# A change to a kernel

A Trainium2 kernel in raw Bass. Each change is traced through the code before it is run; then its result is given, and at the end why.

## The inputs

The reference program's inputs, by name, type and shape:

~~~text
L0_attn_x: float32 [8, 512, 128]
L0_attn_W_qkv: float32 [128, 384]
L0_attn_b_qkv: float32 [384]
L0_attn_W_out: float32 [128, 128]
L0_attn_b_out: float32 [128]
L0_ffn_gate_w: float32 [8, 128]
L0_ffn_w1: float32 [8, 512, 128]
L0_ffn_w2: float32 [8, 128, 512]
L0_ffn_w3: float32 [8, 512, 128]
L0_c: float32 [8, 128]
L0_wmod: float32 [128, 768]
~~~

## The kernel

This version passes the check below. Parts that the changes do not touch are left out, as marked.

~~~python
import concourse.bass as bass
from concourse import mybir
from contextlib import ExitStack
F32 = mybir.dt.float32
F32R = mybir.dt.float32r
BF16 = mybir.dt.bfloat16
I32, U32 = mybir.dt.int32, mybir.dt.uint32
ALU = mybir.AluOpType
ACT = mybir.ActivationFunctionType
AX = mybir.AxisListType
NB, L, D = 8, 512, 128
H, DK = 16, 8
T = NB * L
TB = L // 128
NT = T // 128
G, HG = 4, 4
# ... lines 17 to 23 left out
S_ROW = HG * DK
SLOTS_K = S_ROW // DK
MAX_ROW = (SLOTS_K - 1) * DK
CONSTS, CONST_COLS = {}, 0
for _name, _cols in (("wout", D), ("gate_T", E), ("number", 128), ("before", 128), ("multiple", NT), ("partition", 1), ("bias_v", 1),
                     ("spare_row", NS), ("rank", NT * E)):
    CONSTS[_name] = (CONST_COLS, _cols)
    CONST_COLS += _cols
def clamp_gate(nc, dve, step, gate, sign, mag):
    step(nc.vector.tensor_scalar(sign, gate, 0.0, 2.0, ALU.is_ge, ALU.mult))
    step(nc.vector.tensor_scalar(mag, gate, -1.0, None, ALU.mult))
    step(nc.vector.tensor_tensor(mag, mag, gate, ALU.max))
    step(nc.vector.tensor_scalar(mag, mag, 0.25, None, ALU.max))
    step(nc.vector.scalar_tensor_tensor(gate, sign, -1.0, mag, ALU.add, ALU.mult))
def newton_rstd(nc, step, root, var, half):
    step(nc.vector.reciprocal(root, root))
    step(nc.vector.tensor_tensor(half, root, root, ALU.mult))
    step(nc.vector.tensor_tensor(half, half, var, ALU.mult))
    step(nc.vector.tensor_scalar(half, half, -0.5, 1.5, ALU.mult, ALU.add))
    step(nc.vector.tensor_tensor(root, root, half, ALU.mult))
def qkv_phase(nc, io, keep):
    ctx = ExitStack()
    with ctx:
        sb = lambda n, s, d=F32: ctx.enter_context(nc.sbuf_tensor("a_" + n, s, d))
        sem = lambda n: ctx.enter_context(nc.semaphore("a_" + n))
        ps = [ctx.enter_context(nc.psum_tensor(f"a_ps{i}", [128, 512], F32)) for i in range(8)]
        trans_ps, q_ps, k_ps, v_ps = ps[0:2], ps[2:4], ps[4:6], ps[6:8]
# ... lines 51 to 57 stand in the diff
        mean_var = sb("mean_var", [128, NT, 2])
        var, root, half = sb("var", [128, NT]), sb("root", [128, NT]), sb("half", [128, NT])
        hT = sb("hT", [128, 2, L])
        wqkv, wmod = sb("wqkv", [128, 3 * D]), sb("wmod", [128, 6 * D])
        c_T = sb("c_T", [128, NB])
        bias_qk = sb("bias_qk", [128, 2])
        sign, mag = sb("sign", [128, NB]), sb("mag", [128, NB])
        x_in = [sem(f"x_in{i}") for i in range(NB // 2)]
        w_in, c_in = sem("w_in"), sem("c_in")
        silu_done, mod_done, mod_copied = sem("silu_done"), sem("mod_done"), sem("mod_copied")
        chain = sem("dve_chain")
        stats_done, var_done, root_done, norm_done = sem("stats_done"), sem("var_done"), sem("root_done"), sem("norm_done")
        aggr_done, v_copied = sem("aggr_done"), sem("v_copied")
# ... lines 71 to 95 stand in the diff
                tiles = slice(2 * TB * i, 2 * TB * (i + 1))
                sp.dma_start(x[:, tiles, :], io["x"][:, tiles, :]).then_inc(x_in[i], 16)
            def store(packs, b, slot, rows):
                place = packs[128 * G * b:128 * G * (b + 1), :].rearrange("(h s d) n -> h s d n", s=SLOTS_K, d=DK)
                sp.dma_start(place[:, slot, :, :], rows).then_inc(packed, 16)
            for b in range(NB):
                cols = slice(b * L, (b + 1) * L)
                sp.wait_ge(hi_done, 2 * b + 2)
                store(io["q_packs"], b, 0, q_hi[:, cols])
                store(io["q_packs"], b, 1, q_hi[:, cols])
                store(io["k_packs"], b, 0, k_hi[:, cols])
                store(io["k_packs"], b, 2, k_hi[:, cols])
                sp.wait_ge(lo_done, b + 1)
                store(io["q_packs"], b, 2, q_lo[:, cols])
                store(io["q_packs"], b, 3, q_lo[:, cols])
                store(io["k_packs"], b, 1, k_lo[:, cols])
                if b == 0:
                    sp.wait_ge(unit_rows_done, 1)
                store(io["k_packs"], b, 3, unit_rows[:])
            sp.wait_ge(packed, 16 * 8 * NB)
        @block.scalar
        def _(act):
            act.dma_start(c_T[:], io["c_T"]).then_inc(c_in, 16)
# ... lines 119 to 121 left out
            act.dma_start(ident[:], io["ident"]).then_inc(w_in, 16)
            act.wait_ge(c_in, 32)
            nc.scalar.activation(csil[:], c_T[:], ACT.Silu).then_inc(silu_done, 1)
            def square_root(i):
                tiles = slice(2 * TB * i, 2 * TB * (i + 1))
                act.wait_ge(var_done, i + 1)
                nc.scalar.activation(root[:, tiles], var[:, tiles], ACT.Sqrt).then_inc(root_done, 1)
            square_root(0)
            act.wait_ge(mod_copied, 1)
            act.wait_ge(w_in, 48)
            def modulate(b):
                act.wait_ge(trans_done, b + 1)
                if b >= 2:
                    act.wait_ge(v_done, b - 1)
                nc.scalar.activation(hT[:, b % 2, :], trans_ps[b % 2][:], ACT.Identity,
                                     bias=mod[:, SA, b:b + 1], scale=mod[:, CA, b:b + 1]).then_inc(hT_done, 1)
            modulate(0)
            modulate(1)
            square_root(1)
            for b in range(NB):
                par, cols = b % 2, slice(b * L, (b + 1) * L)
                act.wait_ge(q_done, b + 1)
                nc.scalar.activation(q_hi[:, cols].bitcast(F32R), q_ps[par][:], ACT.Identity,
                                     bias=bias_qk[:, 0:1]).then_inc(hi_done, 1)
                act.wait_ge(k_done, b + 1)
                nc.scalar.activation(k_hi[:, cols].bitcast(F32R), k_ps[par][:], ACT.Identity,
                                     bias=bias_qk[:, 1:2]).then_inc(hi_done, 1)
                if b in (1, 3):
# ... lines 150 to 157 stand in the diff
        @block.vector
        def _(dve):
            n = [0]
            def step(ins):
                n[0] += 1
                ins.then_inc(chain, 1)
                dve.wait_ge(chain, n[0])
            def statistics(i):
                tiles = slice(2 * TB * i, 2 * TB * (i + 1))
                dve.wait_ge(x_in[i], 16)
                if i:
                    dve.wait_ge(aggr_done, i)
                for t in range(2 * TB):
                    last = nc.vector.bn_stats(stats[:, t, :], x[:, 2 * TB * i + t, :])
                last.then_inc(stats_done, 1)
                dve.wait_ge(stats_done, i + 1)
                for t in range(2 * TB):
                    last = nc.vector.bn_aggr(mean_var[:, 2 * TB * i + t, :], stats[:, t, :])
                last.then_inc(aggr_done, 1)
                dve.wait_ge(aggr_done, i + 1)
                nc.vector.tensor_scalar(var[:, tiles], mean_var[:, tiles, 1], EPS, None, ALU.add).then_inc(var_done, 1)
            def inverse_root(i):
                tiles = slice(2 * TB * i, 2 * TB * (i + 1))
                dve.wait_ge(root_done, i + 1)
                newton_rstd(nc, step, root[:, tiles], var[:, tiles], half[:, tiles])
            def normalize(b):
                if b >= 2:
                    dve.wait_ge(trans_done, b - 1)
                for t in range(TB):
                    at = b * TB + t
                    last = nc.vector.tensor_scalar(norm[:, b % 2, t, :], x[:, at, :], mean_var[:, at, 0:1], root[:, at:at + 1],
                                                   ALU.subtract, ALU.mult)
                last.then_inc(norm_done, 1)
            def batch(b):
                par, cols = b % 2, slice(b * L, (b + 1) * L)
                dve.wait_ge(hi_done, 2 * b + 1)
                nc.vector.scalar_tensor_tensor(q_lo[:, cols].bitcast(F32R), q_ps[par][:], bias_qk[:, 0:1],
                                               q_hi[:, cols], ALU.add, ALU.subtract)
                dve.wait_ge(hi_done, 2 * b + 2)
                nc.vector.scalar_tensor_tensor(k_lo[:, cols].bitcast(F32R), k_ps[par][:], bias_qk[:, 1:2],
                                               k_hi[:, cols], ALU.add, ALU.subtract).then_inc(lo_done, 1)
# ... lines 199 to 211 left out
            nc.vector.reduce_sum(first_row[:], ident[:, 0:128:DK], AX.X).then_inc(first_row_done, 1)
# ... lines 213 to 222 left out
        def _(pe):
# ... lines 224 to 230 left out
            def transpose_batch(b, par, first):
# ... lines 232 to 234 left out
                for t in range(TB):
                    last = nc.tensor.transpose(trans_ps[par][:, t * 128:(t + 1) * 128],
                                               norm[:, par, t, :], ident[:])
# ... lines 238 to 243 left out
                nc.tensor.matmul(q_ps[par][:], wqkv[:, 0:D], hT[:, par, :], start=True, stop=True).then_inc(q_done, 1)
                nc.tensor.matmul(k_ps[par][:], wqkv[:, D:2 * D], hT[:, par, :], start=True, stop=True).then_inc(k_done, 1)
                for t in range(TB):
                    last = nc.tensor.matmul(v_ps[par][:, t * D:(t + 1) * D], hT[:, par, t * 128:(t + 1) * 128],
                                            wqkv[:, 2 * D:3 * D], start=True, stop=True)
                last.then_inc(v_done, 1)
            transpose_batch(0, 0, True)
            transpose_batch(1, 1, True)
            for b in range(2):
                project_batch(b, b, True)
                transpose_batch(b + 2, b, False)
            with pe.Fori(1, NB // 2 - 1) as pair:
                for par in range(2):
                    project_batch(pair * 2 + par, par, False)
                    transpose_batch(pair * 2 + 2 + par, par, False)
            for b in range(NB - 2, NB):
                project_batch(b, b % 2, False)
FILLS = [f for a in (0, 2) for f in (
    [(a, 3, 0)], [(a, 2, 0), (a, 0, 384)],
    [(a + 1, 3, 0)], [(a + 1, 2, 0), (a + 1, 0, 384)],
    [(a, 1, 0), (a + 1, 1, 256)])]
NF = len(FILLS)
# ... lines 266 to 295 stand in the diff
        masked, v_done, pv_done, o_copied = sem("masked"), sem("v_done"), sem("pv_done"), sem("o_copied")
        block = ctx.enter_context(nc.Block())
        U = NB * G
        PRO_FILLS = 2 * NF
        def batches(eng, slot):
            for g in range(G):
                slot(0, g, g)
            with eng.Fori(1, NB - 1) as b:
                for g in range(G):
                    slot(b, g, b * G + g)
            for g in range(G):
                slot(NB - 1, g, (NB - 1) * G + g)
        def ahead(u, n):
            return not isinstance(u, int) or u + n < U
        def first(u, n):
            return isinstance(u, int) and u < n
        def where(b, g, n):
# ... lines 313 to 318 stand in the diff
            return (PRO_FILLS + 1 + par * (NF + 1) + 1 + f) % 2
        def bank_of_transpose(par):
            return (PRO_FILLS + 1 + par * (NF + 1)) % 2
        @block.sync
# ... lines 323 to 344 stand in the diff
                    sp.wait_ge(o_copied, u)
                    send_sums(*where(b, g, -1), u - 1)
                if isinstance(u, int) and u == (NB - 1) * G:
                    for par in range(2):
                        sp.wait_ge(sums_out[par], 16 * (u // 2))
                    sp.dma_start(den[0:96, :], sums.rearrange("(h r) n -> h r n", r=32)[0:96, DK, :]).then_inc(den_in, 16)
                if isinstance(u, int) and u == U - 1:
                    sp.wait_ge(den_done, 1)
                    sp.dma_start(io["recips"][0:96, :], den[0:96, :]).then_inc(recip_out, 16)
            batches(sp, slot)
            sp.wait_ge(recip_out, 16)
            sp.wait_ge(o_copied, U)
# ... lines 357 to 373 stand in the diff
                        last = nc.vector.reduce_max(row_max[:, par, 1, parts[0][0]:parts[0][0] + 2],
                                                    bank[:].rearrange("p (j n) -> p j n", j=2), AX.X)
                    else:
                        for j, i, c in parts:
                            last = nc.vector.reduce_max(row_max[:, par, i, j:j + 1],
# ... lines 379 to 412 stand in the diff
                for i in range(TB):
                    last = nc.tensor.transpose(max_ps[bank][0:HG, i * 128:(i + 1) * 128], row_max[:, par, i, :], ident[:])
                last.then_inc(max_T_done, 1)
# ... lines 416 to 436 stand in the diff
                    pe.wait_ge(masked, u * 10 + 10)
                    pe.wait_ge(v_done, u + 1)
                    if not first(u, 1):
                        pe.wait_ge(o_copied, u)
                for j in range(HG):
                    if kt == 2:
                        c, n = 2048 + 256 * (j % 2), 256
                    else:
                        c, n = KEY_COLS[kt][0] + 1024 * (j % 2), KEY_COLS[kt][1]
                    last = nc.tensor.matmul(o_ps[32 * j:32 * j + 32, L - n:L], v_aug[:, par, kt, j, :],
                                            probs[:, par, j // 2, c:c + n], start=(kt == 0), stop=(kt == TB - 1))
                if kt == TB - 1:
                    last.then_inc(pv_done, 1)
            for f in range(NF):
                fill(0, 0, 0, f)
            transpose_max(0, 0, NF % 2)
            for f in range(NF):
                fill(0, 1, 1, f)
            def slot(b, g, u):
                par = g % 2
                fills = list(range(NF)) if ahead(u, 2) else []
                def next_fill():
                    if fills:
                        fill(*where(b, g, 2), u + 2, fills.pop(0))
                for part in SLOT_ORDER:
# ... lines 462 to 464 left out
                    elif kind == "t" and ahead(u, 1):
# ... lines 466 to 472 left out
            for kt in range(TB):
                weigh(U - 1, 1, kt)
        @block.scalar
        def _(act):
            scale = DK ** -0.5
            def negate_max(v, par, bank):
                act.wait_ge(max_T_done, v + 1)
                nc.scalar.activation(neg_max[:, par, :].bitcast(F32R), max_ps[bank][0:HG, :], ACT.Copy,
                                     scale=-1.0).then_inc(neg_done, 1)
            def augment(b, g, u):
                if not first(u, 2):
                    act.wait_ge(pv_done, u - 1)
                nc.scalar.activation(v_aug[:, g % 2, :, :, 0:DK],
                                     v_all[:, bass.ds(b * TB, TB), S_ROW * g:S_ROW * (g + 1)]
                                     .rearrange("p t (j d) -> p t j d", d=DK), ACT.Copy).then_inc(v_done, 1)
            def exps(b, g, u, pair, between=lambda: None):
# ... lines 489 to 491 left out
                for j in (0, 1):
                    act.wait_ge(ab_done, u * HG + 2 * pair + j + 1)
                    nc.scalar.activation(probs[:, par, pair, 1024 * j:1024 * (j + 1)], ab_ps[:, 1024 * j:1024 * (j + 1)],
# ... lines 495 to 498 left out
                nc.scalar.activation(probs[:, par, pair, 2048:PAIR], c_ps[:], ACT.Exp, scale=scale).then_inc(exp_c, 1)
            def copy_sums(b, g, u):
                act.wait_ge(pv_done, u + 1)
                if not first(u, 2):
                    act.wait_ge(sums_out[g % 2], uses(b, g) * 16 - 16)
                nc.scalar.activation(out_T[:, g % 2, :], o_ps[:], ACT.Copy).then_inc(o_copied, 1)
            negate_max(0, 0, NF % 2)
            def slot(b, g, u):
                def next_maxima():
                    if ahead(u, 1):
                        negate_max(u + 1, 1 - g % 2, bank_of_transpose(g % 2))
                exps(b, g, u, 0, next_maxima)
                if not first(u, 1):
                    copy_sums(*where(b, g, -1), u - 1)
# ... lines 513 to 515 left out
            copy_sums(NB - 1, G - 1, U - 1)
        @block.gpsimd
        def _(pool):
# ... lines 519 to 522 left out
            def mask(b, g, u, pair):
                for j in (0, 1):
                    p = probs[:, g % 2, pair, 1024 * j:1024 * (j + 1)]
                    pool.wait_ge(exp_ab, u * HG + 2 * pair + j + 1)
# ... lines 527 to 536 left out
def route_phase(nc, io, keep):
    ctx = ExitStack()
    with ctx:
        sb = lambda n, s, d=F32: ctx.enter_context(nc.sbuf_tensor("c_" + n, s, d))
        sem = lambda n: ctx.enter_context(nc.semaphore("c_" + n))
        ps = [ctx.enter_context(nc.psum_tensor(f"c_ps{i}", [128, 512], F32)) for i in range(8)]
        proj_ps, trans_ps, gate_ps, slot_ps, inv_ps = ps[0:2], ps[2:4], ps[4:6], ps[6], ps[7]
        mod, ident, x1, parts, w13_hi, w13_lo, w2 = (keep[n] for n in ("mod", "ident", "x1", "parts", "w13_hi", "w13_lo", "w2"))
        P_SB, P_CB, P_GB = range(3)
        pv, recip = sb("pv", [128, T]), sb("recip", [128, T])
        attn = sb("attn", [128, 2, L])
        den = keep["den"]
# ... lines 549 to 556 left out
        norm, hT = sb("norm", [128, 2, TB, D]), sb("hT", [128, 2, L])
# ... lines 558 to 560 left out
        number_bf, before, ones = sb("number_bf", [128, 128], BF16), sb("before", [128, 128], BF16), sb("ones", [128, 128], BF16)
# ... lines 562 to 585 left out
        hi_done, lo_done = sem("hi_done"), sem("lo_done")
        diff_done, exp_done = sem("diff_done"), sem("exp_done")
        zeroed, chosen_done, within_done = sem("zeroed"), sem("chosen_done"), sem("within_done")
# ... lines 589 to 592 left out
        sums, recips = io["sums"], io["recips"]
# ... lines 594 to 596 left out
        def weight_piece(piece):
            half_of, kind = slice(E // 2 * (piece // 4), E // 2 * (piece // 4 + 1)), piece % 4
# ... lines 599 to 601 left out
        def raw_piece(piece):
            half_of, kind = slice(E // 2 * (piece // 4), E // 2 * (piece // 4 + 1)), piece % 4
# ... lines 604 to 612 left out
        def _(sp):
            heads = sums.rearrange("(h r) n -> h r n", r=32)
            late = slice(H * EARLY, NB * H)
            def load_x(i):
                sp.dma_start(x1[:, NT // 2 * i:NT // 2 * (i + 1), :], io["x"][:, NT // 2 * i:NT // 2 * (i + 1), :]).then_inc(x_in[i], 16)
            def load_pv(b):
                sp.dma_start(pv[:, L * b:L * (b + 1)], heads[H * b:H * (b + 1), 0:DK, :]).then_inc(sums_in[b], 16)
            def load_recip(b):
                sp.dma_start(recip[:, L * b:L * (b + 1)],
                             recips[H * b:H * (b + 1), None, :].broadcast_to([H, DK, L])).then_inc(sums_in[b], 16)
            for b in range(EARLY):
                load_pv(b)
                load_recip(b)
                if b == 0:
                    load_x(0)
                    for par in range(2):
                        sp.wait_ge(keep["sums_out"][par], 16 * (NB * G // 2))
                    sp.dma_start(den[late, :], heads[late, DK, :]).then_inc(den_in, 16)
# ... lines 631 to 635 left out
            sp.dma_start(recips[late, :], den[late, :]).then_inc(recip_out, 16)
# ... lines 637 to 647 left out
        def _(act):
            act.dma_start(consts[:], io["consts"]).then_inc(w_in, 16)
            act.dma_start(bias_out[:], io["bias_out"].partition_broadcast(128)).then_inc(w_in, 16)
            for part in range(3):
                act.wait_ge(parts_ps_done, part + 2)
                for i in range(2):
                    nc.scalar.activation(parts[:, part, 4 * i:4 * i + 4, :].rearrange("p b c -> p (b c)"), ps[2 + 2 * part + i][:],
                                         ACT.Copy).then_inc(parts_done, 1)
            def copy_hT(b):
# ... lines 657 to 659 left out
                nc.scalar.activation(hT[:, b % 2, :], trans_ps[b % 2][:], ACT.Copy).then_inc(hT_done, 1)
            def copy_logits(b):
                act.wait_ge(gate_done, b + 1)
                nc.scalar.activation(logits[:, TB * b:TB * (b + 1), :].rearrange("p t e -> p (t e)"),
                                     gate_ps[b % 2][:, 0:TB * E], ACT.Copy).then_inc(logits_done, 1)
            def high_parts(piece):
                parts_of = weight_piece(piece)
                act.wait_ge(raw_in[piece], 16 * len(parts_of))
                for hi, lo in parts_of:
                    last = nc.scalar.activation(hi, lo.bitcast(F32), ACT.Copy)
                last.then_inc(hi_done, 1)
# ... lines 671 to 684 left out
            nc.scalar.activation(number_wide, number[:, :, None].broadcast_to([128, 128, 16]), ACT.Copy).then_inc(wide_done, 1)
            for piece in (6, 7):
                high_parts(piece)
            for k in range(2):
                act.wait_ge(hot_done, k + 1)
                nc.scalar.activation(hot[k][:, :, 1, :], hot[k][:, :, 2, :], ACT.Copy, scale=partition).then_inc(by_part_done, 1)
# ... lines 691 to 694 left out
        def _(pool):
            for a in (*scan, *base, ones):
                last = nc.gpsimd.memset(a[:], 1.0 if a is ones else 0.0)
            last.then_inc(zeroed, 1)
            def normalize_attention(b):
# ... lines 700 to 702 left out
                cols = slice(L * b, L * (b + 1))
                nc.gpsimd.tensor_tensor(attn[:, b % 2, :], pv[:, cols], recip[:, cols], ALU.mult).then_inc(attn_done, 1)
            def add_bias(b):
                pool.wait_ge(x_in[b // 4], 16)
                tiles = slice(TB * b, TB * (b + 1))
# ... lines 708 to 715 left out
            for piece in range(8):
                pool.wait_ge(hi_done, piece + 1)
                for hi, lo in weight_piece(piece):
                    nc.gpsimd.tensor_tensor(lo, lo.bitcast(F32), hi.bitcast(F32), ALU.subtract).then_inc(lo_done, 1)
            for k in range(2):
                pool.wait_ge(hot_done, k + 1)
                nc.gpsimd.tensor_tensor(hot[k][:, :, 0, :], hot[k][:, :, 2, :],
                                        number_bf[:, NT * k:NT * (k + 1), None].broadcast_to([128, NT, NS]),
                                        ALU.mult).then_inc(by_place_done, 1)
        @block.tensor
        def _(pe):
            for n, part in enumerate((GA, SB_, CB, GB)):
# ... lines 728 to 732 left out
                for b in range(NB):
                    last = nc.tensor.matmul(ps[2 * n + b // 4][:, b % 4 * D:(b % 4 + 1) * D],
                                            mod[:, part, b:b + 1].broadcast_to([128, 128]), ident[:], start=True, stop=True)
# ... lines 736 to 739 left out
            def project(b, par, first):
# ... lines 741 to 743 left out
                for t in range(TB):
                    last = nc.tensor.matmul(proj_ps[par][:, t * D:(t + 1) * D], attn[:, par, t * 128:(t + 1) * 128],
                                            wout_ga[:, bass.ds(b, 1), :].rearrange("p a c -> p (a c)"),
                                            start=True, stop=True)
                last.then_inc(proj_done, 1)
            def transpose_batch(b, par, first):
# ... lines 750 to 752 left out
                for t in range(TB):
                    last = nc.tensor.transpose(trans_ps[par][:, t * 128:(t + 1) * 128],
                                               h[:, TB * b + t, :], ident[:])
# ... lines 756 to 764 left out
            def pairs(stages):
# ... lines 766 to 768 left out
                with pe.Fori(1, NB // 2) as pair:
# ... lines 770 to 791 left out
        def _(dve):
# ... lines 793 to 802 left out
            for factor, product, done in ((wout, wout_ga, wout_ga_done), (bias_out[:], ga_bias, ga_bias_done)):
                for i in range(2):
                    nc.vector.tensor_tensor(product[:, 4 * i:4 * i + 4, :], ps[i][:].rearrange("p (b c) -> p b c", c=D),
                                            factor[:, None, :].broadcast_to([128, 4, D]), ALU.mult).then_inc(done, 1)
            nc.vector.tensor_copy(number_bf[:], number)
            nc.vector.tensor_copy(before[:], before_f)
            def residual(b):
                tiles = slice(TB * b, TB * (b + 1))
# ... lines 811 to 822 left out
            def variance(i):
                half_of = slice(NT // 2 * i, NT // 2 * (i + 1))
                dve.wait_ge(aggr_done, NB // 2 * (i + 1))
                nc.vector.tensor_scalar(var[:, half_of], mean_var[:, half_of, 1], EPS, None, ALU.add).then_inc(var_done, 1)
            def inverse_root(i):
                half_of = slice(NT // 2 * i, NT // 2 * (i + 1))
                dve.wait_ge(root_done, i + 1)
                newton_rstd(nc, step, root[:, half_of], var[:, half_of], half[:, half_of])
            def second_norm(b):
                for t in range(TB):
                    at = TB * b + t
                    last = nc.vector.scalar_tensor_tensor(norm[:, b % 2, t, :], x1[:, at, :], mean_var[:, at, 0:1],
                                                          parts[:, P_CB, b, :], ALU.subtract, ALU.mult)
                step(last)
                for t in range(TB):
                    at = TB * b + t
                    last = nc.vector.scalar_tensor_tensor(h[:, at, :], norm[:, b % 2, t, :], root[:, at:at + 1],
                                                          parts[:, P_SB, b, :], ALU.mult, ALU.add)
                last.then_inc(h_done, 1)
            for b in range(4):
                residual(b)
                if b == 1:
                    late = slice(H * EARLY, NB * H)
                    dve.wait_ge(den_in, 16)
                    nc.vector.reciprocal(den[late, :], den[late, :]).then_inc(den_done, 1)
# ... lines 848 to 865 left out
            def first_of(hot, values, m):
                step(nc.vector.reduce_max(m, values, AX.X))
                step(tt(tmp[:], values, wide(m), ALU.is_equal))
                step(tt(tmp[:], tmp[:], rank, ALU.mult))
# ... lines 870 to 872 left out
            step(nc.vector.scalar_tensor_tensor(tmp2[:], one_hot[0][:], -3e38, logits[:], ALU.mult, ALU.add))
# ... lines 874 to 876 left out
            dve.wait_ge(zeroed, 1)
# ... lines 878 to 880 left out
            at = 0
            for k in range(5):
                step(tt(tiles_of(1 - at, 0), tiles_of(at, 0), tiles_of(at, 1 << k), ALU.add))
                at = 1 - at
            counts = scan[at][:, PAD + NT - 1, :]
# ... lines 886 to 891 left out
            place = scan[1 - at][:, PAD:PAD + NT, :]
            step(tt(place, slot_ps[:, 0:NT * E].rearrange("p (t e) -> p t e", e=E), tiles_of(at, 1), ALU.add))
            step(nc.vector.scalar_tensor_tensor(place, first_tile[:, None, :].broadcast_to([128, NT, E]), 128.0, place, ALU.mult, ALU.add))
            for k in range(2):
                step(tt(tmp[:], one_hot[k][:], place, ALU.mult))
# ... lines 897 to 929 left out
            step(nc.vector.scalar_tensor_tensor(ident_row[:], place_no, 128.0, part_no, ALU.mult, ALU.add))
            step(ts(place_no, ident_row[:], float(T), -float(T), ALU.is_ge, ALU.mult))
            step(tt(keep["src"][:], ident_row[:], place_no, ALU.add))
            step(ts(used, used, -1.0, 1.0, ALU.mult, ALU.add))
            step(tt(used, used, spare_row[:], ALU.mult))
            step(tt(keep["dst"][:], ident_row[:], used, ALU.add))
def expert_phase(nc, io, keep, out):
    ctx = ExitStack()
    with ctx:
        sb = lambda n, s, d=F32: ctx.enter_context(nc.sbuf_tensor("d_" + n, s, d))
        sem = lambda n: ctx.enter_context(nc.semaphore("d_" + n))
        ps = [ctx.enter_context(nc.psum_tensor(f"d_ps{i}", [128, 512], F32)) for i in range(8)]
        gate_ps, up_ps, y_ps, hT_ps, gT_ps = ps[0:2], ps[2:4], ps[4:6], ps[6], ps[7]
        ident, x1, parts, w13_hi, w13_lo, w2 = (keep[n] for n in ("ident", "x1", "parts", "w13_hi", "w13_lo", "w2"))
# ... lines 944 to 975 left out
        def tiles(eng, step):
            for n in range(BODY):
                step(Tile(0, n))
            with eng.Fori(1, NS // BODY - 1) as body:
# ... lines 980 to 984 left out
        y_view = io["y_rows"][0:2 * T, :].rearrange("(k t p) c -> p k t c", k=2, p=128)
# ... lines 986 to 998 left out
        def _(pool):
            def gather(n):
                place = n % RING
                pool.indirect_dma_start(h[:, place, :], None, io["h_rows"],
                                        bass.IndirectOffsetOnAxis(ap=src[:, n:n + 1], axis=0)).then_inc(h_in[place], 16)
            def scatter(n):
                place = n % RING
                pool.wait_ge(y_done, n + 1)
                pool.indirect_dma_start(io["y_rows"], bass.IndirectOffsetOnAxis(ap=dst[:, n:n + 1], axis=0),
# ... lines 1008 to 1018 left out
            for b in range(NB):
                pool.wait_ge(sum_done, b + 1)
                now = y_both[:, 0, TB * b:TB * (b + 1), :]
                nc.gpsimd.tensor_tensor(now, now, parts[:, P_GB, b:b + 1, :].broadcast_to([128, TB, D]), ALU.mult).then_inc(gated, 1)
        @block.tensor
        def _(pe):
            def transpose_h(i):
# ... lines 1026 to 1028 left out
                nc.tensor.transpose(hT_ps[:, 0:128], h[:, i.place, :], ident[:]).then_inc(hT_done, 1)
            def up(i, e):
# ... lines 1031 to 1033 left out
                weights = lambda w: w[:, bass.ds(e, 1), :].rearrange("p a n -> p (a n)")
                hi, lo = h_hi[:, i.par, :], h_lo[:, i.par, :]
                for w, (acc, done) in enumerate(((gate_ps, gate_done), (up_ps, up_done))):
# ... lines 1037 to 1039 left out
            def transpose_g(i):
# ... lines 1041 to 1043 left out
                for fb in range(FB):
                    last = nc.tensor.transpose(gT_ps[:, fb * 128:(fb + 1) * 128], g[:, i.par, fb * 128:(fb + 1) * 128], ident[:])
                last.then_inc(gT_done, 1)
            def down(i, e):
# ... lines 1048 to 1050 left out
                for fb in range(FB):
                    both = w2[fb][:, bass.ds(e, 1), :].rearrange("p a n -> p (a n)")
                    high = w2[fb][:, bass.ds(e, 1), 0:D].rearrange("p a n -> p (a n)")
# ... lines 1054 to 1059 left out
            def expert(i):
                return pe.value_load(expert_of[0:1, bass.ds(i.n, 1)], min_val=0, max_val=E - 1)
# ... lines 1062 to 1083 left out
        def _(act):
            def high_h(i):
# ... lines 1086 to 1088 left out
                nc.scalar.activation(h_hi[:, i.par, :], hT_ps[:, 0:128], ACT.Copy).then_inc(h_hi_done, 1)
# ... lines 1090 to 1094 left out
            def high_g(i):
# ... lines 1096 to 1098 left out
                nc.scalar.activation(g_hi[:, i.par, :, :].rearrange("p a c -> p (a c)"), gT_ps[:], ACT.Copy).then_inc(g_hi_done, 1)
            def low_y(i):
# ... lines 1101 to 1103 left out
                nc.scalar.activation(y_low[:, i.par, :], y_ps[i.par][:, D:2 * D], ACT.Copy).then_inc(y_low_done, 1)
            nc.scalar.activation(table_only[:], keep["den"][:, 0:1], ACT.Silu)
# ... lines 1106 to 1119 left out
            for b in range(NB):
                if b % 2 == 0:
                    act.wait_ge(both_in[b // 2], 32)
                for t in range(TB * b, TB * (b + 1)):
                    last = nc.scalar.activation(y_both[:, 0, t, :], y_both[:, 0, t, :], ACT.Copy, scale=route_w[:, 0, t:t + 1])
                last.then_inc(first_done, 1)
        @block.vector
        def _(dve):
# ... lines 1128 to 1133 left out
            def multiply(i):
# ... lines 1135 to 1138 left out
                nc.vector.tensor_tensor(g[:, i.par, :], silu[:, i.par, :], up_ps[i.par][:], ALU.mult).then_inc(g_done, 1)
# ... lines 1140 to 1173 left out
            step(nc.vector.scalar_tensor_tensor(tmp2[:], logits[:], -1.0, logits[:], ALU.mult, ALU.max))
            for i in range(2):
                step(tt(tmp[:], tmp2[:], wide(top[i]), ALU.max))
                step(nc.vector.reciprocal(tmp[:], tmp[:]))
                step(nc.vector.scalar_tensor_tensor(tmp[:], diff[i][:], -1.0, tmp[:], ALU.mult, ALU.mult))
# ... lines 1179 to 1181 left out
                step(ts(tmp[:], tmp[:], -1.0, 1.0, ALU.mult, ALU.add))
                step(tt(tmp[:], tmp[:], expd[i][:], ALU.mult))
# ... lines 1184 to 1186 left out
            def weigh(b):
                dve.wait_ge(first_done, b + 1)
                for t in range(TB * b, TB * (b + 1)):
                    last = nc.vector.scalar_tensor_tensor(y_both[:, 0, t, :], y_both[:, 1, t, :], route_w[:, 1, t:t + 1],
                                                          y_both[:, 0, t, :], ALU.mult, ALU.add)
                last.then_inc(sum_done, 1)
            def residual(b):
                dve.wait_ge(gated, b + 1)
                now = slice(TB * b, TB * (b + 1))
                nc.vector.tensor_tensor(x1[:, now, :], x1[:, now, :], y_both[:, 0, now, :], ALU.add).then_inc(out_done, 1)
            weigh(0)
            for b in range(1, NB):
                weigh(b)
                residual(b - 1)
            residual(NB - 1)
def build(nc, io, out):
    io["sums"] = nc.dram_tensor("sums", (NB * G * 128, L), F32, kind="Internal").ap()
    io["q_packs"] = nc.dram_tensor("q_packs", (NB * G * 128, L), F32, kind="Internal").ap()
    io["k_packs"] = nc.dram_tensor("k_packs", (NB * G * 128, L), F32, kind="Internal").ap()
    io["recips"] = nc.dram_tensor("recips", (NB * H, L), F32, kind="Internal").ap()
    io["h_rows"] = nc.dram_tensor("h_rows", (T, D), F32, kind="Internal").ap()
    io["y_rows"] = nc.dram_tensor("y_rows", (2 * T + SLOTS, D), F32, kind="Internal").ap()
    ctx = ExitStack()
    with ctx:
        sb = lambda n, s, d=F32: ctx.enter_context(nc.sbuf_tensor(n, s, d))
        keep = dict(mod=sb("mod", [128, 6, NB]), ident=sb("ident", [128, 128]), den=sb("den", [128, L]),
                    out_T=sb("out_T", [128, 2, L]), sums_out=[ctx.enter_context(nc.semaphore(f"sums_out{i}")) for i in range(2)])
        with ExitStack() as attn:
# ... lines 1215 to 1227 stand in the diff
            attention_phase(nc, io, keep)
            if io.get("stop") == 2:
                return
        keep.update(x1=sb("x1", [128, NT, D]), parts=sb("parts", [128, 3, NB, D]),
                    w13_hi=[sb(f"w{w}_hi", [128, E, FF], F32R) for w in (1, 3)], w13_lo=[sb(f"w{w}_lo", [128, E, FF], F32R) for w in (1, 3)],
                    w2=[sb(f"w2_{fb}", [128, E, 2 * D], F32R) for fb in range(FB)],
                    src=sb("src", [128, NS], U32), dst=sb("dst", [128, NS], U32), expert_of=sb("expert_of", [1, NS], I32),
                    route_w=sb("route_w", [128, 2, NT]))
        keep.update(logits=sb("logits", [128, NT, E]), tmp=sb("tmp", [128, NT, E]), tmp2=sb("tmp2", [128, NT, E]), pick=sb("pick", [128, NT]))
        keep.update({n: [sb(f"{n}{i}", [128, NT, E]) for i in range(2)] for n in ("one_hot", "diff", "expd")},
                    top=[sb(f"top{i}", [128, NT]) for i in range(2)])
        route_phase(nc, io, keep)
        if io.get("stop") == 3:
            return
        expert_phase(nc, io, keep, out)
def layouts(inputs):
    import numpy as np
    a = {k: np.asarray(v) for k, v in inputs.items()}
    rows = lambda m: np.ascontiguousarray(m.reshape(NT, 128, D).transpose(1, 0, 2))
    head_of = (np.arange(128) % S_ROW) // DK
    arrays = {
        "x": np.ascontiguousarray(a["L0_attn_x"]).reshape(T, D),
        "c_T": np.ascontiguousarray(a["L0_c"].T),
        "wmod": a["L0_wmod"],
        "wqkv": a["L0_attn_W_qkv"],
        "bias_qk": np.ascontiguousarray(a["L0_attn_b_qkv"][0:2 * D].reshape(2, D).T),
# ... lines 1254 to 1257 left out
        "ident": np.eye(128, dtype=np.float32),
        "above": (np.triu(np.ones((128, 128)), 1) * -BIG).astype(np.float32),
        "head_mask": (head_of[:, None] == np.arange(HG)[None, :]).astype(np.float32),
        "one_rows": ((np.arange(128) < S_ROW) & (np.arange(128) % DK == 0)).astype(np.float32)[:, None],
    }
    side_by_side = {
        "wout": a["L0_attn_W_out"],
        "gate_T": a["L0_ffn_gate_w"].T,
# ... lines 1266 to 1270 left out
        "spare_row": (2 * T + np.arange(SLOTS)).reshape(NS, 128).T,
# ... lines 1272 to 1275 left out
def kernel(**inputs):
# ... lines 1277 to 1281 left out
    io = {n: nc.dram_tensor("in_" + n, v.shape, mybir.dt.from_np(v.dtype), kind="ExternalInput").ap() for n, v in arrays.items()}
    io["x"] = io["x"].rearrange("(t p) c -> p t c", p=128)
    out = nc.dram_tensor("out_x", (T, D), F32, kind="ExternalOutput").ap()
    build(nc, io, out.rearrange("(t p) c -> p t c", p=128))
    r = run_bass_kernel_spmd(nc, [{"in_" + n: v for n, v in arrays.items()}], core_ids=[0])
    return r.results[0]["out_x"].reshape(NB, L, D)
~~~

## The check

Each version is built for the chip and then run in the instruction-level simulator with its race detector on. The run must end, and the outputs must be finite and agree with the reference within bounds. A version can fail by a data race, a semaphore race, a deadlock, NaN or inf, wrong values, a read of memory that it has not written, or a refusal by the build. The simulator fills memory that was never written with NaN and refuses most reads of bytes that still belong to an earlier tile.

## Change 1, to the kernel above

~~~diff
--- before.py
+++ after.py
@@ -51,7 +51,7 @@
         mod, ident = keep["mod"], keep["ident"]
         csil = sb("csil", [128, NB])
         q_hi, q_lo, k_hi, k_lo = (keep[n] for n in ("q_hi", "q_lo", "k_hi", "k_lo"))
-        q_bf, k_bf, v_all = keep["q_bf"], keep["k_bf"], keep["v_all"]
+        v_all = keep["v_all"]
         x = sb("x", [128, NT, D])
         norm = sb("norm", [128, 2, TB, D])
         stats = sb("stats", [128, 2 * TB, 6])
@@ -71,25 +71,19 @@
         trans_done, hT_done = sem("trans_done"), sem("hT_done")
         q_done, k_done, v_done = sem("q_done"), sem("k_done"), sem("v_done")
         hi_done, lo_done = sem("hi_done"), sem("lo_done")
-        set_in, zeroed = sem("set_in"), sem("zeroed")
+        zeroed = sem("zeroed")
         first_row, unit_rows = sb("first_row", [128, 1]), sb("unit_rows", [128, L])
         first_row_done, unit_rows_done, packed = sem("first_row_done"), sem("unit_rows_done"), sem("packed")
         block = ctx.enter_context(nc.Block())
         @block.gpsimd
         def _(pool):
             v_aug = keep["v_aug"]
-            pool.dma_start(keep["head_mask"][:], io["head_mask"]).then_inc(set_in, 16)
-            nc.gpsimd.memset(keep["q_own"][:].bitcast(F32), 0.0)
             for part, value in ((slice(0, DK), 0.0), (slice(DK, 2 * DK), 1.0), (slice(2 * DK, 32), 0.0)):
                 nc.gpsimd.memset(v_aug[:, :, :, :, part].rearrange("p a t j d -> p (a t j) d"), value)
             nc.gpsimd.memset(unit_rows[:], 0.0).then_inc(zeroed, 1)
             pool.wait_ge(zeroed, 1)
             pool.wait_ge(first_row_done, 1)
             nc.gpsimd.tensor_scalar(unit_rows[:], unit_rows[:], first_row[:], None, ALU.add).then_inc(unit_rows_done, 1)
-            with pool.Fori(0, NB) as b:
-                pool.wait_ge(hi_done, b * 2 + 1)
-                nc.gpsimd.tensor_copy(q_bf[:, bass.ds(b * L, L)], q_hi[:, bass.ds(b * L, L)])
-            pool.wait_ge(set_in, 16)
         @block.sync
         def _(sp):
             for i in range(NB // 2):
@@ -150,8 +144,6 @@
                     square_root(b // 2 + 2)
                 if b + 2 < NB:
                     modulate(b + 2)
-                act.wait_ge(hi_done, 2 * b + 2)
-                nc.scalar.activation(k_bf[:, cols], k_hi[:, cols], ACT.Copy)
                 act.wait_ge(v_done, b + 1)
                 nc.scalar.activation(v_all[:, TB * b:TB * (b + 1), :].rearrange("p t c -> p (t c)"), v_ps[par][:],
                                      ACT.Copy).then_inc(v_copied, 1)
@@ -266,30 +258,30 @@
 KEY_COLS = {0: (0, 512), 1: (512, 384), 3: (896, 128)}
 PAIR = 2560
 SLOT_ORDER = "s0 t s1 f2 w0 f2 w1 f1 w2 w3 f2 s2 f1 s3 f2".split()
-OWN_AT = (0, 2, 5, 8)
 def attention_phase(nc, io, keep):
     ctx = ExitStack()
     with ctx:
         sb = lambda n, s, d=F32: ctx.enter_context(nc.sbuf_tensor("b_" + n, s, d))
         sem = lambda n: ctx.enter_context(nc.semaphore("b_" + n))
         pb = lambda n, w: ctx.enter_context(nc.psum_tensor("b_" + n, [128, w], F32))
-        q_bf, k_bf, v_all, ident = keep["q_bf"], keep["k_bf"], keep["v_all"], keep["ident"]
-        q_own, q_pack, k_pack, v_aug = keep["q_own"], keep["q_pack"], keep["k_pack"], keep["v_aug"]
-        head_mask, sums, den = keep["head_mask"], io["sums"], keep["den"]
+        v_all, ident = keep["v_all"], keep["ident"]
+        q_pack, k_pack, v_aug = keep["q_pack"], keep["k_pack"], keep["v_aug"]
+        sums, den = io["sums"], keep["den"]
         den_in, den_done, recip_out = sem("den_in"), sem("den_done"), sem("recip_out")
         probs = sb("probs", [128, 2, 2, PAIR])
         out_T = keep["out_T"]
         neg_max = sb("neg_max", [HG, 2, L])
         row_max = sb("row_max", [128, 2, TB, HG])
         above_f = sb("above_f", [128, 128])
-        ident_bf, above = sb("ident_bf", [128, 128], BF16), sb("above", [128, 128], BF16)
+        ident_bf, above = sb("ident_bf", [128, 128], BF16), sb("above", [128, 2, 128], BF16)
         ab_ps, c_ps, o_ps = pb("ab_ps", 2048), pb("c_ps", 512), pb("o_ps", 512)
         max_ps = [pb("max_ps0", 512), pb("max_ps1", 512)]
         const_in, const_cast, waited = sem("const_in"), sem("const_cast"), sem("waited")
-        k_in = [sem(f"k_in{i}") for i in range(2)]
-        q_in = [sem(f"q_in{i}") for i in range(2)]
+        k_in = [sem(f"k_in{g}") for g in range(G)]
+        q_in = [sem(f"q_in{g}") for g in range(G)]
+        max_in = [sem(f"max_in{i}") for i in range(2)]
         sums_out = keep["sums_out"]
-        q_own_done, fill_done, red_done = sem("q_own_done"), sem("fill_done"), sem("red_done")
+        fill_done, red_done = sem("fill_done"), sem("red_done")
         max_T_done, neg_done = sem("max_T_done"), sem("neg_done")
         c_half = sem("c_half")
         ab_done, c_done, exp_ab, exp_c = sem("ab_done"), sem("c_done"), sem("exp_ab"), sem("exp_c")
@@ -313,6 +305,8 @@
             return b + (g + n) // G, (g + n) % G
         def uses(b, g):
             return b * 2 + g // 2 + 1
+        def loads(b, g):
+            return b + 1
         def bank_of_fill(v, par, f):
             if isinstance(v, int) and v < 2:
                 return (v * (NF + 1) + f) % 2
@@ -323,22 +317,24 @@
         def _(sp):
             sp.dma_start(above_f[:], io["above"]).then_inc(const_in, 16)
             def load(b, g, u):
-                par, rows = g % 2, bass.ds(u * 128, 128)
-                sp.dma_start(k_pack[:, par, :].bitcast(F32), io["k_packs"][rows, :]).then_inc(k_in[par], 16)
-                sp.dma_start(q_pack[:, par, :].bitcast(F32), io["q_packs"][rows, :]).then_inc(q_in[par], 16)
+                rows = bass.ds(u * 128, 128)
+                sp.dma_start(k_pack[:, g, :].bitcast(F32), io["k_packs"][rows, :]).then_inc(k_in[g], 16)
+                sp.dma_start(q_pack[:, g, :].bitcast(F32), io["q_packs"][rows, :]).then_inc(q_in[g], 16)
             def load_max(b, g):
-                sp.wait_ge(q_in[g % 2], uses(b, g) * 32 - 16)
-                sp.dma_start(q_pack[MAX_ROW:128:S_ROW, g % 2, :].bitcast(F32), neg_max[:, g % 2, :]).then_inc(q_in[g % 2], 16)
+                sp.wait_ge(q_in[g], loads(b, g) * 16)
+                sp.dma_start(q_pack[MAX_ROW:128:S_ROW, g, :].bitcast(F32), neg_max[:, g % 2, :]).then_inc(max_in[g % 2], 16)
             def send_sums(b, g, u):
                 sp.dma_start(sums[bass.ds(u * 128, 128), :], out_T[:, g % 2, :]).then_inc(sums_out[g % 2], 16)
-            load(0, 0, 0)
+            for g in range(3):
+                load(0, g, g)
             sp.wait_ge(neg_done, 1)
             load_max(0, 0)
             def slot(b, g, u):
-                if ahead(u, 1):
+                if ahead(u, 3):
                     if not first(u, 1):
                         sp.wait_ge(c_done, u * 2)
-                    load(*where(b, g, 1), u + 1)
+                    load(*where(b, g, 3), u + 3)
+                if ahead(u, 1):
                     sp.wait_ge(neg_done, u + 2)
                     load_max(*where(b, g, 1))
                 if not first(u, 1):
@@ -357,17 +353,8 @@
             send_sums(NB - 1, G - 1, U - 1)
         @block.vector
         def _(dve):
-            def own_queries(b, g):
-                for j in range(HG):
-                    own_head(b, g, j)
-            def own_head(b, g, j):
-                rows = slice(S_ROW * g, S_ROW * (g + 1))
-                nc.vector.tensor_scalar(q_own[rows, g, j, :], q_bf[rows, bass.ds(b * L, L)],
-                                        head_mask[rows, j:j + 1], None, ALU.mult).then_inc(q_own_done, 1)
-            def maxima(v, par, next_own=None):
+            def maxima(v, par):
                 for f, parts in enumerate(FILLS):
-                    if next_own and f in OWN_AT:
-                        own_head(*next_own, OWN_AT.index(f))
                     dve.wait_ge(fill_done, v * NF + f + 1)
                     bank = max_ps[bank_of_fill(v, par, f)]
                     if len(parts) == 2 and parts[1][1] == 1:
@@ -379,34 +366,46 @@
                                                         bank[:, c:c + 128 * (i + 1)], AX.X)
                     last.then_inc(red_done, 1)
             nc.vector.tensor_copy(ident_bf[:], ident[:]).then_inc(const_cast, 1)
-            own_queries(0, 0)
             dve.wait_ge(const_in, 16)
-            nc.vector.tensor_copy(above[:], above_f[:]).then_inc(const_cast, 1)
-            maxima(0, 0, (0, 1))
-            maxima(1, 1, (0, 2))
+            for i in range(2):
+                nc.vector.tensor_copy(above[:, i, :], above_f[:]).then_inc(const_cast, 1)
+            maxima(0, 0)
+            maxima(1, 1)
             def slot(b, g, u):
                 if ahead(u, 2):
                     dve.wait_ge(max_T_done, u + 1)
-                    maxima(u + 2, g % 2, where(b, g, 3) if ahead(u, 3) else None)
+                    maxima(u + 2, g % 2)
             batches(dve, slot)
             dve.wait_ge(den_in, 16)
             nc.vector.reciprocal(den[0:96, :], den[0:96, :]).then_inc(den_done, 1)
         @block.tensor
         def _(pe):
-            pe.wait_ge(const_cast, 2)
+            pe.wait_ge(const_cast, 3)
             def fill(bv, gv, v, f):
                 if f == 0:
-                    pe.wait_ge(q_own_done, v * HG + HG)
+                    pe.wait_ge(k_in[gv], loads(bv, gv) * 16)
+                    pe.wait_ge(q_in[gv], loads(bv, gv) * 16)
                 if not (isinstance(v, int) and v == 0 and f < 2) and not (f == 0):
                     pe.wait_ge(red_done, v * NF + f - 1)
                 if f == 1 and not (isinstance(v, int) and v == 0):
                     pe.wait_ge(neg_done, v)
                 bank = max_ps[bank_of_fill(v, gv % 2, f)]
-                for j, i, c in FILLS[f]:
-                    nc.tensor.matmul(bank[:, c:c + 128 * (i + 1)], q_own[:, gv, j, i * 128:(i + 1) * 128],
-                                     k_bf[:, bass.ds(bv * L, 128 * (i + 1))], start=True, stop=False)
-                    last = nc.tensor.matmul(bank[:, c + 128 * i:c + 128 * (i + 1)], ident_bf[:], above[:],
+                def products(j, i, c, opens=True):
+                    rows = slice(S_ROW * j, S_ROW * j + MAX_ROW)
+                    nc.tensor.matmul(bank[:, c:c + 128 * (i + 1)], q_pack[rows, gv, i * 128:(i + 1) * 128],
+                                     k_pack[rows, gv, 0:128 * (i + 1)], start=opens, stop=False)
+                def hide_later(c, n):
+                    return nc.tensor.matmul(bank[:, c:c + 128 * n], ident_bf[:], above[:, 0:n, :].rearrange("p a n -> p (a n)"),
                                             start=False, stop=True)
+                parts = FILLS[f]
+                if len(parts) == 2 and parts[0][0] == parts[1][0]:
+                    for at, (j, i, c) in enumerate(parts):
+                        products(j, i, c, at == 0)
+                    last = hide_later(parts[1][2] - 128, 2)
+                else:
+                    for j, i, c in parts:
+                        products(j, i, c)
+                        last = hide_later(c + 128 * i, 1)
                 last.then_inc(fill_done, 1)
             def transpose_max(v, par, bank):
                 pe.wait_ge(red_done, v * NF + NF)
@@ -416,21 +415,20 @@
             def scores(b, g, u, j):
                 par, pair, head = g % 2, u * 2 + j // 2, slice(S_ROW * j, S_ROW * (j + 1))
                 if j == 0:
-                    pe.wait_ge(k_in[par], uses(b, g) * 16)
-                    pe.wait_ge(q_in[par], uses(b, g) * 32)
+                    pe.wait_ge(max_in[par], uses(b, g) * 16)
                 if not (first(u, 1) and j < 2):
                     pe.wait_ge(exp_ab, u * HG + j - 1)
                 for kt, (c, n) in KEY_COLS.items():
                     at = 1024 * (j % 2) + c
-                    last = nc.tensor.matmul(ab_ps[:, at:at + n], k_pack[head, par, kt * 128:(kt + 1) * 128],
-                                            q_pack[head, par, L - n:L], start=True, stop=True)
+                    last = nc.tensor.matmul(ab_ps[:, at:at + n], k_pack[head, g, kt * 128:(kt + 1) * 128],
+                                            q_pack[head, g, L - n:L], start=True, stop=True)
                 last.then_inc(ab_done, 1)
                 if j % 2 == 0 and not (first(u, 1) and j == 0):
                     pe.wait_ge(exp_c, pair)
                 if j % 2:
                     pe.wait_ge(c_half, pair + 1)
-                last = nc.tensor.matmul(c_ps[:, 256 * (j % 2):256 * (j % 2) + 256], k_pack[head, par, 256:384],
-                                        q_pack[head, par, 256:512], start=True, stop=True)
+                last = nc.tensor.matmul(c_ps[:, 256 * (j % 2):256 * (j % 2) + 256], k_pack[head, g, 256:384],
+                                        q_pack[head, g, 256:512], start=True, stop=True)
                 last.then_inc(c_done if j % 2 else c_half, 1)
             def weigh(u, par, kt):
                 if kt == 0:
@@ -1215,13 +1213,10 @@
             ab = lambda n, s, d=F32: attn.enter_context(nc.sbuf_tensor(n, s, d))
             for n in ("q_hi", "q_lo", "k_hi", "k_lo"):
                 keep[n] = ab(n, [128, T])
-            keep["q_bf"], keep["k_bf"] = ab("q_bf", [128, T], BF16), ab("k_bf", [128, T], BF16)
             keep["v_all"] = ab("v_all", [128, NT, D])
-            keep["q_own"] = ab("q_own", [128, G, HG, L], BF16)
-            keep["q_pack"] = ab("q_pack", [128, 2, L], F32R)
-            keep["k_pack"] = ab("k_pack", [128, 2, L], F32R)
+            keep["q_pack"] = ab("q_pack", [128, G, L], F32R)
+            keep["k_pack"] = ab("k_pack", [128, G, L], F32R)
             keep["v_aug"] = ab("v_aug", [128, 2, TB, HG, 32])
-            keep["head_mask"] = ab("head_mask", [128, HG])
             qkv_phase(nc, io, keep)
             if io.get("stop") == 1:
                 return
~~~

### Trace

1. Hunks in order.
- qkv names: `q_bf`, `k_bf` dropped; `v_all` stays.
- qkv pool: semaphore `set_in`, the `head_mask` load, the `q_own` memset and the `q_bf` copy loop go.
- qkv ACT: the `hi_done` wait and the `k_bf` copy go.
- Attention declarations: `above` becomes [128, 2, 128]; `k_in`, `q_in` become four each; `max_in` (two) is new; `q_own_done` goes.
- `loads(b, g)` is new.
- SP: loads run three units ahead into `q_pack[:, g]`, `k_pack[:, g]`; `load_max` increments `max_in`.
- DVE: `own_head` goes; `above` is cast twice.
- PE fill: operands become `q_pack`/`k_pack` F32R rows; one mask matmul serves both parts of a two-part, one-head fill.
- PE scores: index `g`, wait on `max_in`.
- `build`: packs grow to G=4 slots; four tensors go.

2. Removed producers. The pool no longer waits on `hi_done` or `set_in`; those served only `q_bf` and `head_mask`, which no printed line reads now. `unit_rows` still has `zeroed` and `first_row_done`. On ACT, the removed wait guarded only its own read of `k_hi`; the next instruction keeps `act.wait_ge(v_done, b + 1)`. The removed copies incremented nothing, so no waiter loses a count. The guards at lines 238 to 243 are left out of the text, but none could have waited on those copies.

3. Is the operand data right? S_ROW=32, MAX_ROW=24. Head j occupies rows 32j to 32j+31. Stores put q_hi, q_hi, q_lo, q_lo in q slots 0 to 3 and k_hi, k_lo, k_hi, unit in k slots. Rows 0 to 23 give hi·hi + hi·lo + lo·hi. Slot 3, holding the maximum row, is excluded by `slice(S_ROW * j, S_ROW * j + MAX_ROW)`. Starts 0, 32, 64, 96 are legal row-tile positions, and `scores` already uses them with the same F32R tensors. Both operands have 24 rows. The widest output is 512 fp32, one bank.

4. Accumulation bits in `[(a, 2, 0), (a, 0, 384)]`. The first product has start=True over columns 0:384 and clears the bank's bits. The second has start=False over 384:512. Could it add to stale data? The Trainium skill's PSUM page says a matmul without `first_mm` overwrites where the bit is clear, and the bank was cleared by the first product. Then `hide_later(256, 2)` adds `above` to 256:384 (diagonal of i=2) and 384:512 (diagonal of i=0). Both are the proper diagonal blocks.

5. Bits in `[(a, 1, 0), (a + 1, 1, 256)]`. These go through the else branch. Group a is opened and masked at 128:256 before group a+1 clears the bits; data is not cleared, and nothing accumulates to group a later. Values hold.

6. Do different row tiles write one bank at once? Heads a and a+1 lie in different row tiles, and `c_half` shows the hazard is real in `scores`. Between the two products stands `hide_later(c + 128 * i, 1)` with the 128-row `ident_bf`. It shares row groups with both neighbours, and the PE page states that MATMULs start and complete in program order and that tiles overlap only on distinct row groups. So a, the mask and a+1 form a chain. In the one-head fills both products share a row tile. No unordered pair is found, though this rests on the mask in the middle rather than on a semaphore.

7. `fill` at f=0 used to wait on DVE's `q_own_done`; did that protect the bank? NF=10. v=0 f=9 uses bank 1; v=1 f=0 uses (11+0)%2=1. Between them `transpose_max(0, 0, ...)` waits `red_done` 10. v=1 f=9 uses bank 0; v=2 f=0 also bank 0; slot 0 runs `t` (transpose_max(1), `red_done` 20) before its first `f2`. The same order holds in every slot. For f=1 the transpose bank is covered by `neg_done, v`. The own-query wait was redundant here.

8. Loads, first trips. SP loads u=0,1,2 into slots 0,1,2; slot 0 loads u=3 into fresh slot 3. Slot 1 loads u=4 into slot 0 after `c_done` 2, meaning all scores of u=0 are finished. Fills of u=0 precede on PE. The `load_max(0)` write precedes through PE's `max_in` wait. Middle: u=16 loads 19 into slot 3, last used by u=15; `c_done` 32 covers units 0 to 15. Last: u=28 loads 31; u=29 to 31 load nothing.

9. Counts. Unit (b,g) is load b+1 of slot g, so `k_in[g]`, `q_in[g]` reach 16(b+1). For u=4, 32 cannot be passed before load 4, and load 4 is issued after PE consumed 16 and SP itself waited 16 in `load_max`. `max_in[0]` gets 16 for u=0 and 32 for u=2; `uses` gives 1 and 2.

10. Can two `max_in` increments of one parity be in flight? `load_max(30)` in slot 29 has no `c_done` wait. It follows `neg_done` 31, which follows transpose 30, issued by PE in slot 29 after the scores of 28 waited `max_in[0]`. Likewise 31 against 29. The reuse of `neg_max[:, par]` has that same chain: `negate_max(u+1)` follows transpose u+1, after PE consumed the maximum of u-1.

11. Deadlock. PE slot u fills u+2, loaded in SP slot u-1 after `c_done` 2(u-1), i.e. units up to u-2, finished in PE slot u-2. Before it SP needs `o_copied` u-2 in its slot u-2, which comes from weighs in PE slot u-2. Nothing waits forward. In the prologue, loads 0 to 2 precede `neg_done` 1.

12. `const_cast` gets 1 + 2 = 3, all on DVE, and PE waits 3. Both halves of `above` are written before use. SBUF falls: 48 KiB-class removals outweigh 8 KiB of extra packs (16 KiB for `q_bf`/`k_bf`, 16 KiB for `q_own`). `io["head_mask"]` remains an unused input.

13. Weighing. No certain fault was found. The riskiest access is the row-tiled fill products sharing a bank across heads; the full-row mask matmul between them closes it. The reload of `q_pack[:, g]` is closed by `sp.wait_ge(c_done, u * 2)`. The residual risk is a builder or detector rule on mixing F32R row tiles with bf16 in one group. The forecast is a pass.

Verdict before the run: it passes the check (chance of passing: 77 in 100).

### Result

The version failed with a data race.

~~~text
PsumBankConflict: PSUM bank conflict (core 0): PE WRITE(b_max_ps0) and the earlier PE WRITE(b_max_ps0) both use PSUM bank 6, partitions 0-31, and nothing orders them: the earlier instruction is PE instruction #97 and engine PE is only synchronized with PE instructions through #93. PSUM collision: two Tensor Engine matmuls from different row tiles (stationary operands at SBUF partitions 0 and 32, tiling mode 32x128) write the same PSUM bank quadrant (partitions 0-127 and 0-127) without ordering. The PE array runs different row tiles of one tiling mode concurrently; on trn2 this is NRT error 1004 (PSUM_COLLISION) at 4 or more fp32 columns per matmul and silently wrong sums at 1-2 columns.
Prior Instruction I-1215 :  PE Matmult wait:S[b_red_done]>=3 out=[dt.float32@b_max_ps0_set:[[512, 128], [1, 256]]] in=[dt.float32r@k_pack_set:[[2048, 24], [1, 256]], dt.float32r@q_pack_set+128:[[2048, 24], [1, 128]]] start_tensor_calc=True stop_tensor_calc=False tile_size=(32, 128) tile_position=(0, 0) 
Current Instruction I-1217 :  PE Matmult out=[dt.float32@b_max_ps0_set+256:[[512, 128], [1, 256]]] in=[dt.float32r@k_pack_set+65536:[[2048, 24], [1, 256]], dt.float32r@q_pack_set+65664:[[2048, 24], [1, 128]]] start_tensor_calc=True stop_tensor_calc=False tile_size=(32, 128) tile_position=(32, 0) 
~~~

## Trying a fix

The message names two products of one fill: I-1215 (#97, stationary rows from partition 0, columns 0:256 of `b_max_ps0`) and I-1217 (rows from 32, columns 256:512). That is `[(a, 1, 0), (a + 1, 1, 256)]` with a = 0, f = 4, as I-1215's wait `b_red_done` >= 3 confirms. The change's `q_pack[rows, gv, ...]` gives each head its own row tile; `q_own` products used all rows. Only the mask matmul stands between them, and it provides no semaphore wait, so PE is synchronized only through #93. Step 6 wrongly relied on that mask. A repair can make PE wait for head a's completed writes before head a+1's product; f = 9 has the same slip. Reuses of a `max_ps` bank by other fills already follow `red_done`, and `neg_done` for the bank of the transposes. A semaphore on the first mask keeps the shared-bank layout and mends both fills.

~~~diff
--- before.py
+++ after.py
@@ -283,4 +283,5 @@
         sums_out = keep["sums_out"]
         fill_done, red_done = sem("fill_done"), sem("red_done")
+        fill_half = sem("fill_half")
         max_T_done, neg_done = sem("max_T_done"), sem("neg_done")
         c_half = sem("c_half")
@@ -404,7 +405,11 @@
                     last = hide_later(parts[1][2] - 128, 2)
                 else:
-                    for j, i, c in parts:
+                    for at, (j, i, c) in enumerate(parts):
+                        if at:
+                            pe.wait_ge(fill_half, v * 2 + f // (NF // 2) + 1)
                         products(j, i, c)
                         last = hide_later(c + 128 * i, 1)
+                        if at + 1 < len(parts):
+                            last.then_inc(fill_half, 1)
                 last.then_inc(fill_done, 1)
             def transpose_max(v, par, bank):
~~~

PE now waits for head a's mask, and so for the product before it, before the other row tile writes the bank. Each unit increments `fill_half` twice, at f = 4 and f = 9; the waits ask for 2v+1 and 2v+2, and the last value is 64. PE issues each increment before its wait, so no deadlock arises. The remaining risk is a fault hidden later in the loads, the counts or the mixed bf16 and F32R group; the recount found none. Chance of passing: 88 in 100.

The patched version passed the check.

The run confirms that the wait on `fill_half` clears the reported conflict and that no other fault stops the simulated check; the patched version was not run on a chip. The patch cures the fault: PE now waits for the first head's writes. It gives up any overlap between the first head's mask and the second head's product in fills 4 and 9, and keeps all of the change. The printed code shows no other place to mend.

## Why change 1 failed

The deciding rule is in the message and on the Trainium skill's PSUM page: the hardware does not order TensorE writes from different row tiles of one tiling mode into one bank and quadrant, so software must. Before the change no such pair existed here: each product read `q_own[:, gv, j, ...]` and `k_bf[:, ...]` over all 128 partitions, and the memset of `q_own` together with `head_mask` left only the head's own rows nonzero.

Unguarded row tiles of one tiling mode collide on the chip by that page; whether the full-row mask between them would prevent it was not run on a chip.

The trace in hindsight. Step 6 found the right pair and asked the right question, then closed it with "So a, the mask and a+1 form a chain". It took shared row groups with a full-row matmul for an ordering. That MATMULs complete in program order does not stop one matmul's drain from overlapping the next one's fill, by the same TensorE page, and an intervening matmul is not a completion wait. Step 6 also stretched the page: its "only when row_grp differs" is said of LDWEIGHTS overlapping in-flight MATMULs, not of two MATMULs.

The clue was in the step's own hands. It named `c_half`, and `scores` turns that semaphore into `pe.wait_ge(c_half, pair + 1)` between heads sharing `c_ps`; the else branch of `fill` had no such wait. Step 13 repeated the closure while naming this as the riskiest access.

Step 12's "48 KiB-class removals" is false: `q_bf` and `k_bf` take 16 KiB together and `q_own` 16 KiB per partition, so 32 KiB plus 16 bytes of `head_mask` go.

To carry over. When a change replaces full-height matmul operands with per-head row slices, list each PSUM bank and quadrant that two row tiles of one tiling mode write. Give each row tile its own bank, or require a semaphore wait or an explicit PE drain that shows the first tile's writes complete before the second tile writes; do not accept a full-row matmul in between as either.
